# A change to a kernel

A Trainium2 kernel in raw Bass. Each change is traced through the code before it is run; then its result is given, and at the end why.

## The inputs

From the reference program:

~~~python
kernel_name = 'mk_perceiver_d1_seqx_r4_973fd2'
~~~

The reference program's inputs, by name, type and shape:

~~~text
x: float32 [16, 64, 512]
ctx_1024: float32 [16, 1601, 256]
L0_xattn_Wq: float32 [512, 512]
L0_xattn_bq: float32 [512]
L0_xattn_Wk: float32 [256, 512]
L0_xattn_bk: float32 [512]
L0_xattn_Wv: float32 [256, 512]
L0_xattn_bv: float32 [512]
L0_xattn_Wkv_dca: float32 [256, 1024]
L0_xattn_bkv_dca: float32 [1024]
L0_xattn_qn_w: float32 [32]
L0_xattn_qn_b: float32 [32]
L0_xattn_kn_w: float32 [32]
L0_xattn_kn_b: float32 [32]
L0_xattn_kn_dca_w: float32 [32]
L0_xattn_kn_dca_b: float32 [32]
L0_xattn_Wo: float32 [512, 512]
L0_xattn_bo: float32 [512]
L0_attn_Wq: float32 [512, 512]
L0_attn_Wk: float32 [512, 128]
L0_attn_Wv: float32 [512, 128]
L0_attn_Wo: float32 [512, 512]
L0_ffn_w_gate_router: float32 [8, 512]
L0_ffn_w_gate_proj: float32 [8, 192, 512]
L0_ffn_w_up_proj: float32 [8, 192, 512]
L0_ffn_w_down_proj: float32 [8, 512, 192]
~~~

## The kernel

This version passes the check below. Parts that the changes do not touch are left out, as marked.

~~~python
from contextlib import ExitStack
import concourse.bass as bass
from concourse import mybir
ALU = mybir.AluOpType
ACT = mybir.ActivationFunctionType
AX_X = mybir.AxisListType.X
F32 = mybir.dt.float32
F32R = mybir.dt.float32r
U32 = mybir.dt.uint32
I32 = mybir.dt.int32
P = 128
B, SQ, D = 16, 64, 512
SK, DC, DCA = 1601, 256, 16
H, HD = 16, 32
T = B * SQ
NT = T // P
KD = D // P
KC = DC // P
# ... lines 19 to 22 left out
DCA_ROW = 64
PAIRS = H // 2
GROUPS = H // 4
PW = 2 * HD + 1
KV = 4
E_, F = 8, 192
EP = 4
EW = 2 * F
EC = EW // P
# ... lines 32 to 43 left out
        self.nc, self.ctx, self.phase, self.made = nc, ctx, phase, {}
# ... lines 45 to 48 left out
def transposes(pe, bank, src, ident, n=KD):
    for k in range(n):
        last = pe.transpose(bank[:, k * P:(k + 1) * P], src[:, k * P:(k + 1) * P], ident)
    return last
def product(pe, bank, lhs, rhs):
    n = rhs.shape[1]
    for k in range(n):
        last = pe.matmul(bank, lhs[:, k, :], rhs[:, k, :], start=(k == 0), stop=(k == n - 1))
    return last
def split_product(pe, bank, terms, exact=()):
# ... lines 59 to 62 left out
        last = pe.matmul(bank, lhs, rhs, start=(n == 0), stop=(n == len(todo) - 1))
# ... lines 64 to 67 left out
    return nc.scalar.activation(seed, log, ACT.Exp, scale=-0.5)
# ... lines 69 to 75 left out
def load_context(sp, io, g, b, free=None):
    for n, (lo, hi) in enumerate(LANDING):
# ... lines 78 to 82 left out
def prepare(nc, io, g, psum):
    with ExitStack() as ctx:
        def sb(name, shape, dt=F32):
            return ctx.enter_context(nc.sbuf_tensor(name, shape, dt))
        s = Sems(nc, ctx, "prep")
        wk = sb("wk_raw", [P, KC, D])
        wv = sb("wv_raw", [P, KC, D])
        wkd = sb("wkd", [P, KC, D])
        wvd = sb("wvd", [P, KC, D])
        wq = sb("wq", [P, KD, D])
# ... lines 93 to 99 left out
        st = sb("st", [P, NT, 6])
        mv = sb("mv", [P, NT, 2])
        rs = sb("rs", [P, NT])
        rlog = sb("rlog", [P, NT])
        rseed = sb("rseed", [P, NT])
# ... lines 105 to 108 left out
        xn = sb("xn", [P, 2, D])
        xT = sb("xT", [P, 2, KD, P])
# ... lines 111 to 120 left out
        PARTS = ((0, 2), (2, NT))
        def done(i, u):
            return i * 2 + (u + 3)
        def before(i, u):
            return i * 2 + (u + 1)
# ... lines 126 to 171 left out
                def seed(i, u):
                    act.wait_ge(s["qrd"], done(i, u))
                    act.wait_ge(s["qm"], before(i, u))
                    rsqrt_seed(nc, act, qseed[:, u], qlog[:, u], ss[:, u], g.cols[:, 8:9], s["qlog"],
                               done(i, u)).then_inc(s["qseed"], 1)
# ... lines 177 to 232 left out
                def link(ins):
                    chain[0] += 1
                    ins.then_inc(s["chain"], 1)
                    dve.wait_ge(s["chain"], chain[0])
# ... lines 237 to 342 left out
                def turn_x(i, u):
                    pe.wait_ge(s["xn"], done(i, u))
                    pe.wait_ge(s["xe"], before(i, u))
                    transposes(pe, psum[:, u, :], xn[:, u, :], g.ident[:]).then_inc(s["trx"], 1)
# ... lines 347 to 381 left out
def score_maxima(nc, io, g, psum):
    K_BANK, TR_BANK, S_BANK, M_BANK = 0, 1, 2, 4
    ONE = 1
    with ExitStack() as ctx:
        def sb(name, shape, dt=F32):
            return ctx.enter_context(nc.sbuf_tensor(name, shape, dt))
# ... lines 388 to 393 left out
        seed = sb("max_seed", [P, H])
# ... lines 395 to 397 left out
        kT = sb("max_kT", [P, GROUPS, P])
# ... lines 399 to 416 left out
        with nc.Block() as block:
            @block.sync
            def _(sp):
                def chunk(b, c, w):
                    sp.wait_ge(s["krd"], step(b, c))
                    sp.sem_inc(s["gate_sp"], 1)
                    sp.dma_start(y[:, :, 0:w], io["y"][b].rearrange("(k p) t -> p k t", p=P)[:, :, bass.ds(c * P, w)])\
                        .then_inc(s["y"], 16)
# ... lines 425 to 446 left out
                def scores(w, keys):
                    for p in range(PAIRS):
                        lhs = queries[:, p // 2, (p % 2) * P:(p % 2 + 1) * P]
                        last = pe.matmul(psum[:, S_BANK + p // 4, (p % 4) * w:(p % 4 + 1) * w], lhs, keys[:, p // 2, :],
                                         start=True, stop=True)
                    last.then_inc(s["sc"], 1)
                def start(b):
                    pe.wait_ge(s["q"], b * 4 + 4)
                    pe.sem_inc(s["gate"], 1)
# ... lines 456 to 464 left out
                def chunk(b, c, w):
                    n = step(b, c)
                    act.wait_ge(s["krd"], n + ONE)
                    rsqrt_seed(nc, act, seed[0:w], klog[0:w], ss[0:w], g.cols[0:w, 8:9], s["klog"], n).then_inc(s["seed"], 1)
                    act.wait_ge(s["tr"], n)
                    nc.scalar.activation(kT[:, :, 0:w], psum[:, TR_BANK, :].rearrange("p (g t) -> p g t", g=GROUPS)[:, :, 0:w],
                                         ACT.Identity, scale=g.cols[:, 2:3], bias=g.cols[:, 3:4]).then_inc(s["ke"], 1)
# ... lines 472 to 482 left out
            def _(dve):
                links = s["link"]
                def start(b):
                    nc.vector.memset(queries[:], 0.0).then_inc(s["clear"], 1)
                    dve.wait_ge(s["clear"], b + 1)
                    for i in range(4):
                        rows, at = slice(i * HD, (i + 1) * HD), slice(i * SQ, (i + 1) * SQ)
                        nc.vector.tensor_copy(queries[rows, :, at], g.q[rows, :, bass.ds(b * SQ, SQ)]).then_inc(s["q"], 1)
                    nc.vector.memset(best[:, 0], MASKED).then_inc(s["fresh"], 1)
                def chunk(b, c, w):
# ... lines 493 to 524 left out
def cross_attention(nc, io, g, psum):
    K_BANK, V_BANK, TR_BANK, S_BANK, O_BANK = 0, 1, 2, 3, 5
    with ExitStack() as ctx:
        def sb(name, shape, dt=F32):
            return ctx.enter_context(nc.sbuf_tensor(name, shape, dt))
# ... lines 530 to 552 left out
        def done(b, c):
            return b * CH + (CH + c + 1)
        def before(b, c):
            return done(b, c - CH if c == LAST else c - 2 if c >= 2 else c - 3)
# ... lines 557 to 573 left out
        with nc.Block() as block:
            @block.sync
            def _(sp):
                def second_values(b):
                    sp.wait_ge(s["pv"], done(b, -1))
                    sp.dma_start(g.v_last[DCA_ROW:DCA_ROW + DCA, :, PW:2 * PW - 1],
                                 io["vd"][bass.ds(b * DCA, DCA), :].rearrange("t (p n) -> t p n", p=PAIRS))\
                        .then_inc(s["vd"], 16)
                def shifts(b):
# ... lines 583 to 589 stand in the diff
                def batch(b, guarded):
# ... lines 591 to 598 left out
                with sp.If(guard != 0):
                    shifts(0)
                    with sp.Fori(1, B) as b:
                        batch(b, True)
# ... lines 603 to 609 stand in the diff
                act.preload_act_table_set(TABLES)
                for stage in ("yhi", "ke", "ve", "ex", "klog", "kseed"):
                    act.sem_inc(s[stage], CH)
                act.sem_inc(s["oe"], 1)
# ... lines 614 to 628 left out
                def v_evac(b, c):
                    b, c = at(b, c)
                    bank = psum[:, V_BANK, :].rearrange("p (q n) -> p q n", q=PAIRS)
# ... lines 632 to 637 left out
                def seed(b, c):
                    b, c = at(b, c)
                    act.wait_ge(s["krd"], done(b, c))
                    act.wait_ge(s["krs"], before(b, c))
                    rsqrt_seed(nc, act, kseed[:, buf(c)], klog[:, buf(c)], ss[:, buf(c)], g.cols[:, 8:9], s["klog"],
                               done(b, c)).then_inc(s["kseed"], 1)
# ... lines 644 to 649 left out
                def o_evac(b):
# ... lines 651 to 671 left out
                def steps(b, room, guarded):
# ... lines 673 to 689 left out
            def _(pool):
# ... lines 691 to 705 left out
                def normalise(b):
                    pool.wait_ge(s["rc"], b + 1)
                    pool.wait_ge(s["ct"], b + 1)
                    for j in range(2):
                        rows = slice(j * SQ, (j + 1) * SQ)
# ... lines 711 to 732 left out
            def _(dve):
# ... lines 734 to 795 left out
                def steps(b, room, guarded):
# ... lines 797 to 813 left out
            def _(pe):
# ... lines 815 to 835 left out
                def scores(b, c, guarded):
# ... lines 837 to 851 left out
                def weighted(b, c):
# ... lines 853 to 878 left out
                def steps(b, room, guarded):
                    for c in range(CH):
# ... lines 881 to 887 left out
                        if ahead(c, 1, room):
                            scores(b, c + 1, guarded)
                        if c == 2:
# ... lines 891 to 904 stand in the diff
        t1 = sb("t1", [P, 2, D])
        st = sb("sa_st", [P, 2, 6])
        mv = sb("sa_mv", [P, 2, 2])
        rs = sb("sa_rs", [P, 2, 1])
        rlog = sb("sa_rlog", [P, 2, 1])
# ... lines 910 to 923 stand in the diff
        def done(i, u):
# ... lines 925 to 946 stand in the diff
                    act.wait_ge(s["op"], before(i, u))
                    nc.scalar.copy(cx[:, u].rearrange("p (g j) t -> p g j t", g=2),
                                   g.ctxT[:, :, :, bass.ds((i * 2 + u) * P + SQ, P)]).then_inc(s["cx"], 1)
                def seed(i, u):
                    act.wait_ge(s["ba"], done(i, u))
                    act.wait_ge(s["rs"], before(i, u))
                    rsqrt_seed(nc, act, rseed[:, u], rlog[:, u], mv[:, u, 1:2], g.cols[:, 9:10], s["rlog"],
                               done(i, u)).then_inc(s["rseed"], 1)
# ... lines 955 to 999 stand in the diff
                    dve.sem_inc(s[stage], 2)
                dve.wait_ge(s["mask"], 16)
                dve.wait_ge(s["set"], 3)
                def residual(i, u):
                    dve.wait_ge(s["op"], done(i, u))
                    dve.wait_ge(s["x1"], before(i, u))
                    nc.vector.tensor_tensor(t1[:, u], psum[:, OP, :], g.bo[:], ALU.add).then_inc(s["tp"], 1)
                    dve.wait_ge(s["tp"], done(i, u))
                    x = g.x[:, i * 2 + u, :]
                    nc.vector.tensor_tensor(x, x, t1[:, u], ALU.add).then_inc(s["x1"], 1)
                def stats(i, u):
                    dve.wait_ge(s["x1"], done(i, u))
                    dve.wait_ge(s["ba"], before(i, u))
                    dve.sem_inc(s["gate"], 1)
# ... lines 1014 to 1016 left out
                    dve.sem_inc(s["gate"], 1)
                    nc.vector.bn_aggr(mv[:, u], st[:, u]).then_inc(s["ba"], 1)
                def norm(i, u):
# ... lines 1020 to 1023 left out
                    dve.wait_ge(s["trx"], before(i, u))
                    nc.vector.tensor_scalar(xn[:, u], g.x[:, i * 2 + u, :], mv[:, u, 0:1], rs[:, u],
                                            ALU.subtract, ALU.mult).then_inc(s["xn"], 1)
# ... lines 1027 to 1036 stand in the diff
                    dve.wait_ge(s["ex"], before(i, u))
                    nc.vector.scalar_tensor_tensor(
                        out=sm[:, u], in0=psum[:, SB:SB + 2, :].rearrange("p a (h t) -> p (a h) t", t=SQ), scalar=SCALE,
# ... lines 1040 to 1044 left out
                    nc.vector.tensor_tensor(sm[:, u], sm[:, u], spread(mx[:, u], SQ), ALU.subtract).then_inc(s["sb"], 1)
                def normalise(i, u):
                    dve.wait_ge(s["pv"], done(i, u))
                    dve.wait_ge(s["co"], before(i, u))
                    for a in range(2):
                        bank = psum[:, PB + a, 0:8 * VW].rearrange("p (h n) -> p h n", n=VW)
# ... lines 1051 to 1054 left out
                    for a in range(2):
                        bank = psum[:, PB + a, 0:8 * VW].rearrange("p (h n) -> p h n", n=VW)
                        last = nc.vector.tensor_tensor(head_view(co[:, u])[:, 8 * a:8 * a + 8, :], bank[:, :, 0:HD],
                                                       spread(ri[:, u, 8 * a:8 * a + 8], HD), ALU.mult)
                    last.then_inc(s["co"], 1)
# ... lines 1060 to 1090 stand in the diff
                    if u:
                        pe.wait_ge(s["xe"], last_one(i, u))
# ... lines 1093 to 1117 stand in the diff
                    pe.wait_ge(s["sm"], last_one(i, u))
# ... lines 1119 to 1147 stand in the diff
                    if u:
                        pe.wait_ge(s["cte"], last_one(i, u))
# ... lines 1150 to 1176 stand in the diff
        def sb(name, shape, dt=F32):
            return ctx.enter_context(nc.sbuf_tensor(name, shape, dt))
# ... lines 1179 to 1185 stand in the diff
        rseed = sb("moe_rseed", [P, NT])
        rtmp = sb("moe_rtmp", [P, NT])
        xn = sb("moe_xn", [P, 2, D])
        xT = sb("moe_xT", [P, 2, KD, P])
        x_hi = sb("moe_xhi", [P, NT, KD, P], F32R)
        x_lo = sb("moe_xlo", [P, NT, KD, P], F32R)
        sc = sb("moe_sc", [P, NT, E_])
# ... lines 1193 to 1196 left out
        ex = sb("moe_ex", [P, NT])
        ex1 = sb("moe_ex1", [P, NT])
# ... lines 1199 to 1216 stand in the diff
            @block.sync
# ... lines 1218 to 1245 stand in the diff
                act.preload_act_table_set(TABLES)
                act.wait_ge(s["ba"], NT)
                rsqrt_seed(nc, act, rseed[:], rlog[:], mv[:, :, 1], g.cols[:, 9:10], s["rlog"], 1).then_inc(s["rseed"], 1)
                for t in range(NT):
                    u = t % 2
                    act.wait_ge(s["trx"], t + 1)
# ... lines 1252 to 1258 stand in the diff
                nc.scalar.activation(ex[:], gap[:], ACT.Exp).then_inc(s["ex"], 1)
                for stage in ("sg", "hhi"):
                    act.sem_inc(s[stage], 2)
# ... lines 1262 to 1276 left out
                        high(i, v, NT - 1)
            @block.vector
# ... lines 1279 to 1289 stand in the diff
                for t in range(NT):
                    if t >= 2:
                        dve.wait_ge(s["trx"], t - 1)
# ... lines 1293 to 1301 left out
                chain = [0]
                def link(ins):
                    chain[0] += 1
                    ins.then_inc(s["chain"], 1)
# ... lines 1306 to 1312 stand in the diff
                for t in range(NT):
                    last = nc.vector.max_index(out=idx[:, t, :], in_max=top[:, t, :], in_values=sc[:, t, :])
# ... lines 1315 to 1321 left out
                for n in range(2):
                    link(nc.vector.tensor_tensor(pick[:, n], iota[:].unsqueeze(1).to_broadcast([P, NT, E_]),
# ... lines 1324 to 1333 stand in the diff
                    dve.wait_ge(s["trh"], chunk(i, v, t - 2))
                    for n in range(2):
# ... lines 1336 to 1341 left out
                def low(i, v, t):
                    dve.wait_ge(s["hhi"], chunk(i, v, t))
                    dve.wait_ge(s["dp"], chunk(i, v, t - 2))
                    nc.vector.tensor_tensor(h_lo[:, t % 2], psum[:, TR + t % 2, 0:EW].rearrange("p (k t) -> p k t", k=EC),
                                            h_hi[:, t % 2].bitcast(F32), ALU.subtract).then_inc(s["hlo"], 1)
                def add(i, v, t):
                    dve.wait_ge(s["dp"], chunk(i, v, t))
# ... lines 1349 to 1385 stand in the diff
                    pe.wait_ge(s["hd"], chunk(i, v, t))
# ... lines 1387 to 1401 stand in the diff
                            if 1 <= t <= NT:
                                down(i, v, t - 1)
                            if t >= 2:
                                down2(i, v, t - 2)
def build(nc, io):
    with ExitStack() as ctx:
        psum = ctx.enter_context(nc.psum_tensor("psum", [P, 8, 512], F32))
        class Shared:
            pass
        g = Shared()
        def sb(stack, name, shape, dt=F32):
# ... lines 1413 to 1425 stand in the diff
                g.guard = sb(xa, "guard", [1, 1], I32)
                g.bk = sb(xa, "bk_sb", [P, D])
# ... lines 1428 to 1441 left out
                g.v_last = sb(xa, "v_last", [P, PAIRS, 2 * PW])
                g.ctx = sb(xa, "ctx_sb", [P, PAIRS, HD])
# ... lines 1444 to 1449 stand in the diff
    import numpy as np
    import concourse.bacc as bacc
# ... lines 1452 to 1461 left out
    rows = np.arange(P)
# ... lines 1463 to 1466 left out
    arrays = {
# ... lines 1468 to 1477 left out
        "select": np.stack([np.ones(P), np.zeros(P), rows < LM, (rows >= DCA_ROW) & (rows < DCA_ROW + DCA)]).reshape(2, 2, P)
                    .swapaxes(0, 1).reshape(2, 2 * P).astype(f32),
# ... lines 1480 to 1488 stand in the diff
        "wd": a["L0_ffn_w_down_proj"].transpose(0, 2, 1).reshape(E_ * F, D),
# ... lines 1490 to 1492 left out
    io = {k[3:]: nc.dram_tensor(k, v.shape, F32, kind="ExternalInput").ap() for k, v in arrays.items()}
# ... lines 1494 to 1499 left out
~~~

## The check

Each version is built for the chip and then run in the instruction-level simulator with its race detector on. The run must end, and the outputs must be finite and agree with the reference within bounds. A version can fail by a data race, a semaphore race, a deadlock, NaN or inf, wrong values, a read of memory that it has not written, or a refusal by the build. The simulator fills memory that was never written with NaN and refuses most reads of bytes that still belong to an earlier tile.

## Change 1, to the kernel above

~~~diff
--- before.py
+++ after.py
@@ -583,7 +583,7 @@
                     if not isinstance(b, int):
                         sp.wait_ge(s["qb"], b * parts(True))
                     sp.dma_start(shift_raw[:], io["shift"][b].rearrange("(s q) n -> s (q n)", s=2)).then_inc(s["shift"], 16)
-                for dst, src in ((g.sa_wq, io["sa_wq"]), (g.sa_wk, io["sa_wk"]), (g.sa_wo, io["sa_wo"])):
+                for dst, src in ((g.sa_wq, io["sa_wq"]), (g.sa_wo, io["sa_wo"])):
                     sp.dma_start(dst[:], src.rearrange("(k p) n -> p k n", p=P)).then_inc(s["sa_w"], 16)
                 second_values(0)
                 sp.dma_start(select_raw[:].rearrange("s n p -> s (n p)"), io["select"]).then_inc(s["select"], 16)
@@ -603,7 +603,7 @@
                 with sp.Else():
                     with sp.Fori(1, B) as b:
                         batch(b, False)
-                sp.wait_ge(s["sa_w"], 48)
+                sp.wait_ge(s["sa_w"], 32)
                 sp.wait_ge(s["select"], 16)
             @block.scalar
             def _(act):
@@ -891,14 +891,23 @@
                             turn_ctx(b)
                 batches(pe, first, steps)
                 turn_ctx(B)
+def load_experts(sp, io, g, e, n):
+    if n < 2:
+        return sp.dma_start(g.raw[:, n, :].rearrange("p (k n) -> p k n", k=KD),
+                            io[("wg", "wu")[n]].rearrange("(k p) n -> p k n", p=P)[:, :, e * EW:(e + 1) * EW])
+    return sp.dma_start(g.raw[:, n, :].rearrange("p (k n) -> p k n", k=EC),
+                        io["wd"][e * EW:(e + 1) * EW, :].rearrange("(k p) n -> p k n", p=P))
+def expert_buffers(nc, stack, v):
+    return [[stack.enter_context(nc.sbuf_tensor(f"{name}_{part}{v}", [P, k, n], F32R, side="right")) for part in ("hi", "lo")]
+            for name, k, n in (("wg", KD, EW), ("wu", KD, EW), ("wd", EC, D))]
 def self_attention(nc, io, g, psum):
     VW = HD + 1
-    OP, TR, QB, KB, SB, PB = 0, 1, 2, 3, 4, 6
+    OP, TR, QB, KV_BANK, SB, PB = 0, 1, 2, 3, 4, 6
     with ExitStack() as ctx:
         def sb(name, shape, dt=F32):
             return ctx.enter_context(nc.sbuf_tensor(name, shape, dt))
         s = Sems(nc, ctx, "sa")
-        wo, wq, wk, wo2 = g.wo, g.sa_wq, g.sa_wk, g.sa_wo
+        wo, wq, wo2 = g.wo, g.sa_wq, g.sa_wo
         wv = sb("sa_wv", [P, KD, P])
         mask = sb("mask", [P, SQ])
         cx = sb("cx", [P, 2, KD, P])
@@ -910,14 +919,15 @@
         rseed = sb("sa_rseed", [P, 2, 1])
         rtmp = sb("sa_rtmp", [P, 2, 1])
         xn = sb("sa_xn", [P, 2, D])
-        xT = sb("sa_xT", [P, 2, KD, P])
+        xT = sb("sa_xT", [P, 2, KD, P + SQ])
         qT = sb("sa_qT", [P, 2, GROUPS, P])
-        kT = sb("sa_kT", [P, 2, KV, 2, 4, SQ])
-        vv = sb("sa_v", [P, 2, KV, VW])
+        wk = sb("sa_wk", [P, KD, P])
+        kT = sb("sa_kT", [P, 2, 2, KV, SQ])
+        vv = sb("sa_v", [P, 2, 2, KV, 2, VW])
         sm = sb("sa_s", [P, 2, H, SQ])
         mx = sb("sa_mx", [P, 2, H])
-        pr = sb("sa_p", [P, 2, H, P])
-        pT = sb("sa_pT", [P, 2, H, P])
+        pr = sb("sa_p", [P, 2, H, SQ])
+        pT = sb("sa_pT", [P, 2, PAIRS, P])
         ri = sb("sa_ri", [P, 2, H])
         co = sb("sa_o", [P, 2, D])
         cT = sb("sa_oT", [P, 2, KD, P])
@@ -925,22 +935,40 @@
             return i * 2 + (u + 3)
         def before(i, u):
             return i * 2 + (u + 1)
+        def rounds(eng, steps):
+            with eng.Fori(0, NT // 2 - 1) as i:
+                steps(i, True)
+            steps(NT // 2 - 1, False)
         def last_one(i, u):
             return i * 2 + (u + 2)
         with nc.Block() as block:
             @block.sync
             def _(sp):
                 sp.dma_start(mask[:], io["mask"]).then_inc(s["mask"], 16)
-                sp.dma_start(wv[:], io["sa_wv"].rearrange("(k p) n -> p k n", p=P)).then_inc(s["wv"], 16)
+                for dst, src in ((wk, io["sa_wk"]), (wv, io["sa_wv"])):
+                    sp.dma_start(dst[:], src.rearrange("(k p) n -> p k n", p=P)).then_inc(s["wkv"], 16)
+                for n in range(3):
+                    load_experts(sp, io, g, 0, n).then_inc(s["raw"], 16)
+                    sp.wait_ge(s["raw"], 16 * (n + 1))
             @block.gpsimd
             def _(pool):
-                nc.gpsimd.memset(vv[:], 1.0).then_inc(s["set"], 1)
-                nc.gpsimd.memset(pr[:], 0.0).then_inc(s["set"], 1)
+                nc.gpsimd.memset(vv[:], 0.0).then_inc(s["zero"], 1)
                 nc.gpsimd.memset(kT[:], 0.0).then_inc(s["set"], 1)
+                pool.wait_ge(s["zero"], 1)
+                for b in range(2):
+                    pool.wait_ge(s["set"], b + 1)
+                    nc.gpsimd.memset(vv[b * SQ:(b + 1) * SQ, :, :, :, b, HD].rearrange("p u j v -> p (u j) v"), 1.0).then_inc(s["set"], 1)
+                pool.wait_ge(s["set"], 3)
+                for n, (hi, lo) in enumerate(g.experts[0]):
+                    hi, lo = (w[:].rearrange("p k n -> p (k n)") for w in (hi, lo))
+                    pool.wait_ge(s["raw"], 16 * (n + 1))
+                    nc.gpsimd.tensor_copy(hi, g.raw[:, n, :]).then_inc(s["whi"], 1)
+                    pool.wait_ge(s["whi"], n + 1)
+                    nc.gpsimd.tensor_tensor(lo, g.raw[:, n, :], hi.bitcast(F32), ALU.subtract)
             @block.scalar
             def _(act):
                 act.preload_act_table_set(TABLES)
-                for stage in ("cx", "xe", "qe", "ve", "ex", "pe0", "pe1", "pe2", "pe3", "cte", "rlog", "rseed"):
+                for stage in ("cx", "xe", "qe", "ve", "ex", "pe0", "pe1", "cte", "rlog", "rseed"):
                     act.sem_inc(s[stage], 2)
                 act.wait_ge(s["set"], 3)
                 def ctx_chunk(i, u):
@@ -955,45 +983,62 @@
                 def x_evac(i, u):
                     act.wait_ge(s["trx"], done(i, u))
                     act.wait_ge(s["vp"], before(i, u))
-                    nc.scalar.copy(xT[:, u], psum[:, TR, :].rearrange("p (k t) -> p k t", k=KD)).then_inc(s["xe"], 1)
+                    bank = psum[:, TR, :].rearrange("p (k t) -> p k t", k=KD)
+                    nc.scalar.copy(xT[:, u, :, 0:P], bank)
+                    nc.scalar.copy(xT[:, u, :, P:P + SQ], bank[:, :, 0:SQ]).then_inc(s["xe"], 1)
                 def qv_evac(i, u):
                     act.wait_ge(s["qp"], done(i, u))
                     act.wait_ge(s["sp"], before(i, u))
                     nc.scalar.copy(qT[:, u], psum[:, QB, :].rearrange("p (g t) -> p g t", g=GROUPS)).then_inc(s["qe"], 1)
                     act.wait_ge(s["vp"], done(i, u))
                     act.wait_ge(s["pv"], before(i, u))
-                    nc.scalar.copy(vv[:, u, :, 0:HD], psum[:, OP, 0:P].rearrange("p (h d) -> p h d", h=KV)).then_inc(s["ve"], 1)
+                    bank = psum[:, KV_BANK, P:3 * P].rearrange("p (r v d) -> p r v d", r=2, v=KV)
+                    for b in range(2):
+                        rows = slice(b * SQ, (b + 1) * SQ)
+                        for r in range(2):
+                            last = nc.scalar.copy(vv[rows, u, b ^ r, :, b, 0:HD], bank[rows, r])
+                    last.then_inc(s["ve"], 1)
                 def exps(i, u):
                     act.wait_ge(s["sb"], done(i, u))
-                    act.wait_ge(s["pt3"], before(i, u))
-                    for j in range(2):
-                        rows = slice(j * SQ, (j + 1) * SQ)
-                        last = nc.scalar.activation(pr[rows, u, :, rows], sm[rows, u], ACT.Exp)
-                    last.then_inc(s["ex"], 1)
+                    act.wait_ge(s["pt1"], before(i, u))
+                    nc.scalar.activation(pr[:, u], sm[:, u], ACT.Exp).then_inc(s["ex"], 1)
                 def p_evac(i, u, n):
                     act.wait_ge(s[f"pt{n}"], done(i, u))
                     act.wait_ge(s["pv"], before(i, u))
                     nc.scalar.copy(pT[:, u, 4 * n:4 * n + 4, :],
-                                   psum[:, (QB, KB)[n % 2], :].rearrange("p (h t) -> p h t", h=4)).then_inc(s[f"pe{n}"], 1)
+                                   psum[:, (QB, KV_BANK)[n], :].rearrange("p (h t) -> p h t", h=4)).then_inc(s[f"pe{n}"], 1)
                 def o_evac(i, u):
                     act.wait_ge(s["trc"], done(i, u))
                     act.wait_ge(s["op2"], before(i, u))
                     nc.scalar.copy(cT[:, u], psum[:, TR, :].rearrange("p (k t) -> p k t", k=KD)).then_inc(s["cte"], 1)
-                with act.Fori(0, NT // 2) as i:
-                    for u in range(2):
-                        ctx_chunk(i, u)
-                    for u in range(2):
-                        seed(i, u)
-                    for u in range(2):
-                        x_evac(i, u)
+                for u in range(2):
+                    ctx_chunk(0, u)
+                seed(0, 0)
+                seed(0, 1)
+                x_evac(0, 0)
+                x_evac(0, 1)
+                def steps(i, more):
                     for u in range(2):
                         qv_evac(i, u)
+                    if more:
+                        for u in range(2):
+                            ctx_chunk(i + 1, u)
                     for u in range(2):
                         exps(i, u)
-                        for n in range(4):
-                            p_evac(i, u, n)
-                    for u in range(2):
-                        o_evac(i, u)
+                    for n in range(2):
+                        p_evac(i, 0, n)
+                    if more:
+                        seed(i + 1, 0)
+                    for n in range(2):
+                        p_evac(i, 1, n)
+                    o_evac(i, 0)
+                    if more:
+                        seed(i + 1, 1)
+                    o_evac(i, 1)
+                    if more:
+                        x_evac(i + 1, 0)
+                        x_evac(i + 1, 1)
+                rounds(act, steps)
             @block.vector
             def _(dve):
                 for stage in ("tp", "x1", "bs", "ba", "rn1", "rn2", "rs", "xn", "ke", "sm", "mx", "sb", "ri", "co", "x2"):
@@ -1027,10 +1072,10 @@
                 def keys(i, u):
                     dve.wait_ge(s["kp"], done(i, u))
                     dve.wait_ge(s["sp"], before(i, u))
-                    bank = psum[:, KB, :].rearrange("p (h b t) -> p h b t", h=KV, b=2)
-                    for n in range(4):
+                    bank = psum[:, KV_BANK, 0:P].rearrange("p (j t) -> p j t", j=2)
+                    for n in range(KV):
                         rows = slice(n * HD, (n + 1) * HD)
-                        last = nc.vector.tensor_copy(kT[rows, u, :, :, n, :], bank[rows])
+                        last = nc.vector.tensor_copy(kT[rows, u, :, n, :], bank[rows])
                     last.then_inc(s["ke"], 1)
                 def softmax(i, u):
                     dve.wait_ge(s["sp"], done(i, u))
@@ -1060,31 +1105,43 @@
                 def residual2(i, u):
                     dve.wait_ge(s["op2"], done(i, u))
                     x = g.x[:, i * 2 + u, :]
-                    nc.vector.tensor_tensor(x, x, psum[:, OP, :], ALU.add).then_inc(s["x2"], 1)
-                with dve.Fori(0, NT // 2) as i:
-                    for u in range(2):
-                        residual(i, u)
-                    for u in range(2):
-                        stats(i, u)
-                    for u in range(2):
-                        norm(i, u)
+                    nc.vector.tensor_tensor(x, x, psum[:, (OP, PB)[u], :], ALU.add).then_inc(s["x2"], 1)
+                def stats2(i, u):
+                    dve.wait_ge(s["x2"], done(i, u))
+                    dve.sem_inc(s["gate"], 1)
+                    nc.vector.bn_stats(g.st[:, i * 2 + u, :], g.x[:, i * 2 + u, :])
+                def first_half(i, u):
+                    residual(i, u)
+                    stats(i, u)
+                    norm(i, u)
+                first_half(0, 0)
+                first_half(0, 1)
+                def steps(i, more):
                     for u in range(2):
                         keys(i, u)
+                    for u in range(2):
                         softmax(i, u)
+                    if more:
+                        first_half(i + 1, 0)
                     for u in range(2):
                         normalise(i, u)
+                    if more:
+                        first_half(i + 1, 1)
                     for u in range(2):
                         residual2(i, u)
+                    for u in range(2):
+                        stats2(i, u)
+                rounds(dve, steps)
             @block.tensor
             def _(pe):
-                for stage in ("op", "trx", "qp", "kp", "vp", "sp", "pt0", "pt1", "pt2", "pt3", "pv", "trc", "op2"):
+                for stage in ("op", "trx", "qp", "kp", "vp", "sp", "pt0", "pt1", "pv", "trc", "op2"):
                     pe.sem_inc(s[stage], 2)
                 def out_product(i, u):
                     pe.wait_ge(s["cx"], done(i, u))
                     if u:
-                        pe.wait_ge(s["tp"], last_one(i, u))
+                        pe.wait_ge(s["tp"], done(i, 0))
                     else:
-                        pe.wait_ge(s["x2"], last_one(i, u))
+                        pe.wait_ge(s["x2"], last_one(i - 1, 0))
                     product(pe, psum[:, OP, :], cx[:, u], wo[:]).then_inc(s["op"], 1)
                 def turn_x(i, u):
                     pe.wait_ge(s["xn"], done(i, u))
@@ -1093,25 +1150,26 @@
                     else:
                         pe.wait_ge(s["cte"], last_one(i, u))
                     transposes(pe, psum[:, TR, :], xn[:, u, :], g.ident[:]).then_inc(s["trx"], 1)
-                def heads_T(bank, w, u):
-                    for n in range(GROUPS):
-                        for k in range(KD):
-                            last = pe.matmul(psum[:, bank, n * P:(n + 1) * P], w[:, k, n * P:(n + 1) * P], xT[:, u, k, :],
-                                             start=(k == 0), stop=(k == KD - 1))
-                    return last
                 def qkv(i, u):
                     pe.wait_ge(s["xe"], done(i, u))
                     if u:
                         pe.wait_ge(s["qe"], last_one(i, u))
+                    else:
+                        pe.wait_ge(s["pe0"], last_one(i, u))
+                    for n in range(GROUPS):
+                        for k in range(KD):
+                            last = pe.matmul(psum[:, QB, n * P:(n + 1) * P], wq[:, k, n * P:(n + 1) * P], xT[:, u, k, 0:P],
+                                             start=(k == 0), stop=(k == KD - 1))
+                    last.then_inc(s["qp"], 1)
+                    if u:
                         pe.wait_ge(s["ke"], last_one(i, u))
                         pe.wait_ge(s["ve"], last_one(i, u))
                     else:
-                        pe.wait_ge(s["pe2"], last_one(i, u))
-                        pe.wait_ge(s["pe3"], last_one(i, u))
-                        pe.wait_ge(s["tp"], done(i, 1))
-                    heads_T(QB, wq, u).then_inc(s["qp"], 1)
-                    heads_T(KB, wk, u).then_inc(s["kp"], 1)
-                    product(pe, psum[:, OP, 0:P], xT[:, u], wv[:]).then_inc(s["vp"], 1)
+                        pe.wait_ge(s["pe1"], last_one(i, u))
+                    product(pe, psum[:, KV_BANK, 0:P], wk, xT[:, u, :, 0:P]).then_inc(s["kp"], 1)
+                    for r in range(2):
+                        last = product(pe, psum[:, KV_BANK, (r + 1) * P:(r + 2) * P], xT[:, u, :, r * SQ:r * SQ + P], wv[:])
+                    last.then_inc(s["vp"], 1)
                 def scores(i, u):
                     pe.wait_ge(s["qe"], done(i, u))
                     pe.wait_ge(s["ke"], done(i, u))
@@ -1119,29 +1177,33 @@
                     for n in range(GROUPS):
                         for j in range(2):
                             rows = slice(j * SQ, (j + 1) * SQ)
-                            last = pe.matmul(psum[rows, SB + n // 2, (n % 2) * 4 * SQ:(n % 2 + 1) * 4 * SQ],
-                                             qT[:, u, n, rows], kT[:, u, n, j].rearrange("p a t -> p (a t)"),
-                                             start=True, stop=True)
+                            out = psum[rows, SB + n // 2, :].rearrange("p (v b t) -> p v b t", v=KV, b=2)[:, :, n % 2, :]
+                            last = pe.matmul(out, qT[:, u, n, rows], kT[:, u, j], start=True, stop=True)
                     last.then_inc(s["sp"], 1)
                 def turn_probs(i, u):
                     pe.wait_ge(s["ex"], done(i, u))
-                    for n in range(4):
-                        if n >= 2:
-                            pe.wait_ge(s[f"pe{n - 2}"], done(i, u))
-                        elif u:
-                            pe.wait_ge(s[f"pe{n + 2}"], last_one(i, u))
+                    for n in range(2):
+                        if u:
+                            pe.wait_ge(s[f"pe{n}"], last_one(i, u))
+                        elif n == 0:
+                            pe.wait_ge(s["qe"], done(i, 1))
                         else:
-                            pe.wait_ge(s[("qe", "ke")[n]], done(i, 1))
-                        transposes(pe, psum[:, (QB, KB)[n % 2], :],
-                                   pr[:, u, 4 * n:4 * n + 4, :].rearrange("p h t -> p (h t)"), g.ident[:]).then_inc(s[f"pt{n}"], 1)
+                            pe.wait_ge(s["ke"], done(i, 1))
+                            pe.wait_ge(s["ve"], done(i, 1))
+                        transposes(pe, psum[:, (QB, KV_BANK)[n], :],
+                                   pr[:, u, 8 * n:8 * n + 8, :].rearrange("p h t -> p (h t)"), g.ident[:]).then_inc(s[f"pt{n}"], 1)
                 def weighted(i, u):
                     pe.wait_ge(s["ve"], done(i, u))
                     pe.wait_ge(s["co"], last_one(i, u))
-                    for h in range(H):
-                        if h % 4 == 0:
-                            pe.wait_ge(s[f"pe{h // 4}"], done(i, u))
-                        last = pe.matmul(psum[:, PB + h // 8, (h % 8) * VW:(h % 8 + 1) * VW], pT[:, u, h, :],
-                                         vv[:, u, h // 4, :], start=True, stop=True)
+                    if u == 0:
+                        pe.wait_ge(s["x2"], last_one(i, u))
+                    for p in range(PAIRS):
+                        if p % 4 == 0:
+                            pe.wait_ge(s[f"pe{p // 4}"], done(i, u))
+                        for j in range(2):
+                            rows = slice(j * SQ, (j + 1) * SQ)
+                            last = pe.matmul(psum[rows, PB + p // 4, (p % 4) * 2 * VW:(p % 4 + 1) * 2 * VW], pT[:, u, p, rows],
+                                             vv[:, u, j, p % 4].rearrange("p b n -> p (b n)"), start=True, stop=True)
                     last.then_inc(s["pv"], 1)
                 def turn_out(i, u):
                     pe.wait_ge(s["co"], done(i, u))
@@ -1150,27 +1212,43 @@
                     else:
                         pe.wait_ge(s["xe"], done(i, 1))
                     transposes(pe, psum[:, TR, :], co[:, u, :], g.ident[:]).then_inc(s["trc"], 1)
-                def out_product2(i, u):
+                def out_product2(i, u, more):
                     pe.wait_ge(s["cte"], done(i, u))
                     if u:
-                        pe.wait_ge(s["x2"], last_one(i, u))
+                        pe.wait_ge(s["co"], done(i, 1))
+                    elif more:
+                        pe.wait_ge(s["tp"], done(i + 1, 1))
                     else:
-                        pe.wait_ge(s["ve"], done(i, 1))
-                    product(pe, psum[:, OP, :], cT[:, u], wo2[:]).then_inc(s["op2"], 1)
-                pe.wait_ge(s["wv"], 16)
-                with pe.Fori(0, NT // 2) as i:
-                    for stage in (out_product, turn_x):
-                        for u in range(2):
-                            stage(i, u)
-                    for u in range(2):
-                        qkv(i, u)
-                        scores(i, u)
-                    for u in range(2):
-                        turn_probs(i, u)
-                        weighted(i, u)
-                    for stage in (turn_out, out_product2):
-                        for u in range(2):
-                            stage(i, u)
+                        pe.wait_ge(s["tp"], done(i, 1))
+                    product(pe, psum[:, (OP, PB)[u], :], cT[:, u], wo2[:]).then_inc(s["op2"], 1)
+                pe.wait_ge(s["wkv"], 32)
+                pe.wait_ge(s["cx"], done(0, 0))
+                product(pe, psum[:, OP, :], cx[:, 0], wo[:]).then_inc(s["op"], 1)
+                out_product(0, 1)
+                turn_x(0, 0)
+                turn_x(0, 1)
+                def steps(i, more):
+                    qkv(i, 0)
+                    qkv(i, 1)
+                    scores(i, 0)
+                    scores(i, 1)
+                    if more:
+                        out_product(i + 1, 0)
+                    turn_probs(i, 0)
+                    weighted(i, 0)
+                    turn_probs(i, 1)
+                    weighted(i, 1)
+                    turn_out(i, 0)
+                    if more:
+                        out_product(i + 1, 1)
+                    turn_out(i, 1)
+                    out_product2(i, 0, more)
+                    if more:
+                        turn_x(i + 1, 0)
+                    out_product2(i, 1, more)
+                    if more:
+                        turn_x(i + 1, 1)
+                rounds(pe, steps)
 def experts(nc, io, g, psum):
     UP, TR, DN = 2, 4, 6
     with ExitStack() as ctx:
@@ -1179,7 +1257,6 @@
         s = Sems(nc, ctx, "moe")
         wr = sb("wr", [P, KD, E_])
         iota = sb("iota", [P, E_])
-        st = sb("moe_st", [P, NT, 6])
         mv = sb("moe_mv", [P, NT, 2])
         rs = sb("moe_rs", [P, NT])
         rlog = sb("moe_rlog", [P, NT])
@@ -1199,18 +1276,15 @@
         w12 = sb("moe_w12", [P, 2, NT])
         pick = sb("moe_pick", [P, 2, NT, E_])
         wt = sb("moe_wt", [P, NT, E_])
-        raw = sb("moe_raw", [P, 3, KD * EW])
-        wg_hi = sb("wg_hi", [P, 2, KD, EW], F32R)
-        wg_lo = sb("wg_lo", [P, 2, KD, EW], F32R)
-        wu_hi = sb("wu_hi", [P, 2, KD, EW], F32R)
-        wu_lo = sb("wu_lo", [P, 2, KD, EW], F32R)
-        wd_hi = sb("wd_hi", [P, 2, EC, D], F32R)
-        wd_lo = sb("wd_lo", [P, 2, EC, D], F32R)
         act_g = sb("moe_g", [P, 2, EW])
         hid = sb("moe_h", [P, 2, EW])
         h_hi = sb("moe_hhi", [P, 2, EC, P], F32R)
         h_lo = sb("moe_hlo", [P, 2, EC, P], F32R)
-        weights = ((wg_hi, wg_lo), (wu_hi, wu_lo), (wd_hi, wd_lo))
+        weights = g.experts + [expert_buffers(nc, ctx, 1)]
+        def flat(w):
+            return w[:].rearrange("p k n -> p (k n)")
+        def split_done(i, v, n):
+            return i * 6 + (v * 3 + n + 4)
         def chunk(i, v, t):
             return i * (2 * NT) + (v * NT + t + 3)
         with nc.Block() as block:
@@ -1218,28 +1292,22 @@
             def _(sp):
                 sp.dma_start(wr[:], io["wr"].rearrange("(k p) n -> p k n", p=P)).then_inc(s["wr"], 16)
                 sp.dma_start(iota[:], io["iota"].partition_broadcast(P)).then_inc(s["wr"], 16)
-                with sp.Fori(0, EP) as e:
-                    for n, name in enumerate(("wg", "wu")):
-                        sp.wait_ge(s["wlo"], e * 3 + (n + 1))
-                        sp.dma_start(raw[:, n, :].rearrange("p (k n) -> p k n", k=KD),
-                                     io[name].rearrange("(k p) n -> p k n", p=P)[:, :, bass.ds(e * EW, EW)])\
-                            .then_inc(s[name], 16)
-                    sp.wait_ge(s["wlo"], e * 3 + 3)
-                    sp.dma_start(raw[:, 2, :].rearrange("p (k n) -> p k n", k=EC),
-                                 io["wd"][bass.ds(e * EW, EW), :].rearrange("(k p) n -> p k n", p=P)).then_inc(s["wd"], 16)
+                for e in range(EP):
+                    for n in range(3):
+                        if e:
+                            sp.wait_ge(s["wlo"], e * 3 + (n + 1))
+                        load_experts(sp, io, g, (e + 1) % EP, n).then_inc(s[f"raw{n}"], 16)
                 for t in range(NT):
                     sp.wait_ge(s["ya"], chunk(1, 1, t))
                     sp.dma_start(io["out"].rearrange("(t p) d -> p t d", p=P)[:, t, :], g.x[:, t, :]).then_inc(s["out"], 16)
                 sp.wait_ge(s["out"], 16 * NT)
             @block.gpsimd
             def _(pool):
-                pool.sem_inc(s["wlo"], 3)
                 with pool.Fori(0, EP // 2) as i:
                     for v in range(2):
-                        for n, (hi, lo) in enumerate(weights):
-                            pool.wait_ge(s["whi"], i * 6 + (v * 3 + n + 1))
-                            nc.gpsimd.tensor_tensor(lo[:, v].rearrange("p k n -> p (k n)"), raw[:, n, :],
-                                                    hi[:, v].rearrange("p k n -> p (k n)").bitcast(F32),
+                        for n, (hi, lo) in enumerate(weights[1 - v]):
+                            pool.wait_ge(s["whi"], split_done(i, v, n))
+                            nc.gpsimd.tensor_tensor(flat(lo), g.raw[:, n, :], flat(hi).bitcast(F32),
                                                     ALU.subtract).then_inc(s["wlo"], 1)
             @block.scalar
             def _(act):
@@ -1252,7 +1320,7 @@
                     if t >= 2:
                         act.wait_ge(s["rp"], t - 1)
                         act.wait_ge(s["xlo"], t - 1)
-                    nc.scalar.copy(xT[:, u], psum[:, u, :].rearrange("p (k t) -> p k t", k=KD)).then_inc(s["xe"], 1)
+                    nc.scalar.copy(xT[:, u], psum[:, TR + u, :].rearrange("p (k t) -> p k t", k=KD)).then_inc(s["xe"], 1)
                     act.wait_ge(s["xe"], t + 1)
                     nc.scalar.copy(x_hi[:, t], xT[:, u]).then_inc(s["xhi"], 1)
                 act.wait_ge(s["gap"], 1)
@@ -1279,11 +1347,9 @@
             def _(dve):
                 for stage in ("hd", "hlo", "ya"):
                     dve.sem_inc(s[stage], 2)
+                dve.sem_inc(s["whi"], 3)
                 for t in range(NT):
-                    nc.vector.bn_stats(st[:, t, :], g.x[:, t, :]).then_inc(s["bs"], 1)
-                for t in range(NT):
-                    dve.wait_ge(s["bs"], t + 1)
-                    nc.vector.bn_aggr(mv[:, t, :], st[:, t, :]).then_inc(s["ba"], 1)
+                    nc.vector.bn_aggr(mv[:, t, :], g.st[:, t, :]).then_inc(s["ba"], 1)
                 dve.wait_ge(s["rseed"], 1)
                 rsqrt_refine(nc, dve, rs[:], rtmp[:], mv[:, :, 1], LN_EPS, rseed[:], s["rn1"], s["rn2"], 1).then_inc(s["rs"], 1)
                 dve.wait_ge(s["rs"], 1)
@@ -1306,7 +1372,7 @@
                     dve.wait_ge(s["chain"], chain[0])
                 dve.wait_ge(s["rp"], NT)
                 dve.wait_ge(s["wr"], 32)
-                link(nc.vector.tensor_copy(sc[:], psum[:, 2, 0:NT * E_].rearrange("p (t e) -> p t e", t=NT)))
+                link(nc.vector.tensor_copy(sc[:], psum[:, DN + 1, 0:NT * E_].rearrange("p (t e) -> p t e", t=NT)))
                 for t in range(NT):
                     last = nc.vector.max(out=top[:, t, :], in_=sc[:, t, :])
                 link(last)
@@ -1324,10 +1390,10 @@
                                                  spread(idf[:, :, n], E_), ALU.is_equal))
                     link(nc.vector.tensor_tensor(pick[:, n], pick[:, n], spread(w12[:, n], E_), ALU.mult))
                 link(nc.vector.tensor_tensor(wt[:], pick[:, 0], pick[:, 1], ALU.add))
-                def weights_high(i, v):
-                    for n, (hi, _) in enumerate(weights):
-                        dve.wait_ge(s[("wg", "wu", "wd")[n]], i * 32 + (v * 16 + 16))
-                        nc.vector.tensor_copy(hi[:, v].rearrange("p k n -> p (k n)"), raw[:, n, :]).then_inc(s["whi"], 1)
+                def weights_high(i, v, n):
+                    dve.wait_ge(s[f"raw{n}"], i * 32 + (v * 16 + 16))
+                    dve.wait_ge(s["dp"], chunk(i, v, -1))
+                    nc.vector.tensor_copy(flat(weights[1 - v][n][0]), g.raw[:, n, :]).then_inc(s["whi"], 1)
                 def hidden(i, v, t):
                     dve.wait_ge(s["sg"], chunk(i, v, t))
                     dve.wait_ge(s["gp"], chunk(i, v, t))
@@ -1349,37 +1415,42 @@
                     nc.vector.tensor_tensor(g.x[:, t, :], g.x[:, t, :], psum[:, DN + t % 2, :], ALU.add).then_inc(s["ya"], 1)
                 with dve.Fori(0, EP // 2) as i:
                     for v in range(2):
-                        weights_high(i, v)
                         for t in range(NT):
                             hidden(i, v, t)
                             if t:
                                 low(i, v, t - 1)
                             if t >= 2:
                                 add(i, v, t - 2)
+                            if 2 <= t < 5:
+                                weights_high(i, v, t - 2)
                         low(i, v, NT - 1)
                         add(i, v, NT - 2)
                         add(i, v, NT - 1)
             @block.tensor
             def _(pe):
-                for t in range(NT):
-                    u = t % 2
+                def turn_x(t):
                     pe.wait_ge(s["xn"], t + 1)
                     if t >= 2:
                         pe.wait_ge(s["xe"], t - 1)
-                    transposes(pe, psum[:, u, :], xn[:, u, :], g.ident[:]).then_inc(s["trx"], 1)
-                    if t == 0:
-                        pe.wait_ge(s["wr"], 32)
+                    transposes(pe, psum[:, TR + t % 2, :], xn[:, t % 2, :], g.ident[:]).then_inc(s["trx"], 1)
+                def router(t):
                     pe.wait_ge(s["xe"], t + 1)
-                    product(pe, psum[:, 2, t * E_:(t + 1) * E_], xT[:, u], wr[:]).then_inc(s["rp"], 1)
+                    product(pe, psum[:, DN + 1, t * E_:(t + 1) * E_], xT[:, t % 2], wr[:]).then_inc(s["rp"], 1)
+                turn_x(0)
+                pe.wait_ge(s["wr"], 32)
+                for t in range(1, NT):
+                    turn_x(t)
+                    router(t - 1)
+                router(NT - 1)
                 for stage in ("gp", "trh", "dp"):
                     pe.sem_inc(s[stage], 2)
+                pe.sem_inc(s["wlo"], 3)
                 pe.wait_ge(s["xlo"], NT)
-                pe.wait_ge(s["chain"], 1)
                 def gate_up(i, v, t):
                     pe.wait_ge(s["hd"], chunk(i, v, t - 2))
-                    for bank, (hi, lo) in ((t % 2, weights[0]), (UP + t % 2, weights[1])):
+                    for bank, (hi, lo) in ((t % 2, weights[v][0]), (UP + t % 2, weights[v][1])):
                         last = split_product(pe, psum[:, bank, 0:EW],
-                                             [(x_hi[:, t, k, :], x_lo[:, t, k, :], hi[:, v, k, :], lo[:, v, k, :])
+                                             [(x_hi[:, t, k, :], x_lo[:, t, k, :], hi[:, k, :], lo[:, k, :])
                                               for k in range(KD)])
                     last.then_inc(s["gp"], 1)
                 def down(i, v, t):
@@ -1387,15 +1458,18 @@
                     pe.wait_ge(s["hlo"], chunk(i, v, t - 2))
                     transposes(pe, psum[:, TR + t % 2, :], hid[:, t % 2, :], g.ident[:], EC).then_inc(s["trh"], 1)
                 def down2(i, v, t):
+                    wd_hi, wd_lo = weights[v][2]
                     pe.wait_ge(s["hhi"], chunk(i, v, t))
                     pe.wait_ge(s["hlo"], chunk(i, v, t))
                     pe.wait_ge(s["ya"], chunk(i, v, t - 2))
+                    if v == 0 and t == 1:
+                        pe.wait_ge(s["chain"], 1)
                     split_product(pe, psum[:, DN + t % 2, :],
-                                  [(h_hi[:, t % 2, k, :], h_lo[:, t % 2, k, :], wd_hi[:, v, k, :], wd_lo[:, v, k, :])
+                                  [(h_hi[:, t % 2, k, :], h_lo[:, t % 2, k, :], wd_hi[:, k, :], wd_lo[:, k, :])
                                    for k in range(EC)]).then_inc(s["dp"], 1)
                 with pe.Fori(0, EP // 2) as i:
                     for v in range(2):
-                        pe.wait_ge(s["wlo"], i * 6 + (v * 3 + 6))
+                        pe.wait_ge(s["wlo"], split_done(i, v, -1))
                         for t in range(NT + 2):
                             if t < NT:
                                 gate_up(i, v, t)
@@ -1413,13 +1487,14 @@
             return stack.enter_context(nc.sbuf_tensor(name, shape, dt))
         g.x = sb(ctx, "x_sb", [P, NT, D])
         g.ident = sb(ctx, "ident_sb", [P, P])
+        g.st = sb(ctx, "x_stats", [P, NT, 6])
         g.cols = sb(ctx, "cols_sb", [P, 10])
+        moe = ctx.enter_context(ExitStack())
         with ExitStack() as out_ctx:
             g.bo = sb(out_ctx, "bo_sb", [P, D])
             g.ctxT = sb(out_ctx, "ctxT", [P, 2, 2, T + SQ])
             g.wo = sb(out_ctx, "xa_wo", [P, KD, D])
             g.sa_wq = sb(out_ctx, "sa_wq", [P, KD, D])
-            g.sa_wk = sb(out_ctx, "sa_wk", [P, KD, D])
             g.sa_wo = sb(out_ctx, "sa_wo", [P, KD, D])
             g.landed = [out_ctx.enter_context(nc.semaphore(f"context_{n}")) for n in range(len(LANDING))]
             with ExitStack() as xa:
@@ -1444,6 +1519,8 @@
                 prepare(nc, io, g, psum)
                 score_maxima(nc, io, g, psum)
                 cross_attention(nc, io, g, psum)
+            g.raw = moe.enter_context(nc.sbuf_tensor("expert_raw", [P, 3, KD * EW], F32, side="right"))
+            g.experts = [expert_buffers(nc, moe, 0)]
             self_attention(nc, io, g, psum)
         experts(nc, io, g, psum)
 def kernel(**inputs):
@@ -1480,9 +1557,9 @@
         "ident": np.eye(P, dtype=f32),
         "mask": np.where(np.arange(SQ)[None] <= rows[:, None] % SQ, 0.0, MASKED).astype(f32),
         "iota": np.arange(E_, dtype=f32),
-        "sa_wq": a["L0_attn_Wq"],
-        "sa_wk": np.repeat(a["L0_attn_Wk"].reshape(D, KV, 1, HD), 4, 2).reshape(D, D),
-        "sa_wv": a["L0_attn_Wv"], "sa_wo": a["L0_attn_Wo"],
+        "sa_wq": a["L0_attn_Wq"].reshape(D, KV, 4, HD).swapaxes(1, 2).reshape(D, D),
+        "sa_wk": a["L0_attn_Wk"], "sa_wv": a["L0_attn_Wv"],
+        "sa_wo": a["L0_attn_Wo"].reshape(KV, 2, 2, HD, D).transpose(1, 0, 2, 3, 4).reshape(D, D),
         "wr": a["L0_ffn_w_gate_router"].T,
         "wg": a["L0_ffn_w_gate_proj"].transpose(2, 0, 1).reshape(D, E_ * F),
         "wu": a["L0_ffn_w_up_proj"].transpose(2, 0, 1).reshape(D, E_ * F),
~~~

### Trace

**Step 1. Hunks in order.**
- `sa_wk` leaves the early loads, and the `sa_w` wait drops from 48 to 32.
- `load_experts` and `expert_buffers` are new. Bank 3 becomes `KV_BANK`, and `wk` is local.
- `xT` grows to 192 columns. `kT`, `vv`, `pr` and `pT` change shape.
- Sync loads `wk`/`wv` on `wkv` and three raw expert weight blocks on `raw`. Pool does the fills and the first expert split.
- ACT: double copy into `xT`, V read from bank 3, one exp, two `p_evac`, pipelined rounds.
- DVE: `keys` reads bank 3 columns 0:128, `residual2` uses bank 0 or 6, and `stats2` is new.
- PE: new `qkv`, `scores`, `turn_probs`, `weighted`, `out_product2` and order.
- Experts: statistics from `g.st`, two weight sets, raw reload, `whi`/`wlo` counts, router banks 4, 5 and 7.
- Build: `g.st` is new, and `g.raw` and `g.experts` are on the right side. Host: permuted `sa_wq`/`sa_wo`, compact `sa_wk`.

**Step 2. Loads and fills.** `sa_w` now has two DMAs, 2·16 = 32, matching its wait. `wkv` gets 32 and PE waits for the full 32. `raw` has one DMA in flight at a time, since sync waits `16 * (n + 1)` after each. Pool zeroes `vv` (`zero` = 1) and `kT` (`set` = 1). The two fills of ones then raise `set` to 2 and 3, each after its wait. ACT and DVE wait for 3. `pr` no longer needs zeros, because the exp writes all of `pr[:, u]`.

**Step 3. Do the head permutations agree?** The new `sa_wq` order is (g, v). `scores` for group n writes bank `SB + n // 2` at (v, b = n % 2), so the slot is 8a + 2v + b, with original head 4v + 2a + b. `sa_wo.reshape(KV, 2, 2, ...)` transposed by (1, 0, 2) is (a, v, b), the same order. `kT` is block diagonal: rows n·32 hold only `kT[rows, u, :, n, :]`.

For V, r = 1 uses token columns 64..191, that is blocks 1 and 0. Row half b then holds block b^r and is stored in `vv[rows, u, b ^ r, :, b, 0:HD]`. In `weighted`, rows of `pT` are (b, key), and `vv[:, u, j, p % 4]` has block j in both halves. Slot pair p is v = p % 4. The values agree.

**Step 4. Does the pipelined order deadlock?** `done` is 2i+u+3, with initial counts of 2. At i = 0, PE runs `qkv`, `scores`, then `out_product(1, 0)`, which needs `x2` ≥ 2 (initial) and `cx` ≥ 5. ACT gives the latter after `qv_evac(0, ·)`. DVE's `first_half(1, 0)` needs `op` ≥ 5 and the seed that ACT issues after `p_evac(0, 0, ·)`. Those need only `ex`, already produced.

`weighted(0, 1)` needs `co` ≥ 3, from `normalise(0, 0)`, which follows that half. `out_product(1, 1)` needs `tp` ≥ 5. `first_half(1, 1)` then takes `op` = 6, ACT's `seed(1, 1)` follows `o_evac(0, 0)`, and `out_product2(0, 0)` needs `tp` ≥ 6. Then `turn_x(1, 0)` needs `cte` ≥ 4, given by `o_evac(0, 1)`. A middle trip only adds 2 to each value. At i = 3 the `more` parts vanish and `tp` ≥ 10 is already met. There is no cycle.

**Step 5. Banks 0, 1, 2, 6.** Bank 0: `out_product(i + 1, 0)` follows `residual2(i - 1, 0)` through `x2` ≥ 2i+2, and `out_product2(i, 0)` follows `residual(i + 1, 1)` through `tp`. Bank 6: `out_product2(i, 1)` waits for `co` done(i, 1), and `weighted(i + 1, 0)` waits for `x2` ≥ 2i+4. Bank 1 alternates on `xe` and `cte`. Bank 2 alternates on `qe` and `pe0`. All are closed by waits.

**Step 6. Bank 3.** `qkv` writes K: `product(pe, psum[:, KV_BANK, 0:P], wk, ...).then_inc(s["kp"], 1)`. Directly behind it PE runs eight matmuls into `psum[:, KV_BANK, (r + 1) * P:(r + 2) * P]`, the same 2 KiB bank over all 128 partitions, ending in `vp`. Between `kp` and `vp` there is no PE wait.

What holds DVE's read? `keys` waits `s["kp"]` done(i, u) and `s["sp"]` before(i, u). At (0, 0) these are `kp` ≥ 3 and `sp` ≥ 1; the second is met from the start. DVE has finished `first_half(0, 1)` by then or soon after, so `bank[rows]` may be read from bank 3 columns 0:128 while PE writes columns 128:384. At (0, 1), `kp` ≥ 4 and `sp` ≥ 2 are equally weak, and DVE is idle there. At i = 3 the pattern is unchanged.

Disjoint columns do not save this. The Trainium skill's PSUM page says a TensorE write against a VectorE read in one bank and 32-partition quadrant raises a collision, disjoint columns included, and tells authors to guard by bank.

**Step 7. A second pair on bank 3.** `qv_evac` reads `bank[rows, r]` after `vp` ≥ done(i, u), with no wait on `ke`. Nothing orders this ACT read against DVE's four `tensor_copy` reads of the same bank. The same page counts ScalarE-read with VectorE-read as a collision. The old code kept K in bank 3 and V in bank 0, so both pairs are new.

**Step 8. Accumulation bits in bank 3.** Each group is finished before the next `start=True`. That start clears bits and leaves data, so K survives. Values stand.

**Step 9. Experts.** Pool's last subtract into `lo` and DVE's `bn_stats` into `g.st` carry no increment. Their consumers are in the next Block, whose boundary code is not printed. The old phases rely on Block boundaries for `g.x` too, but there `x2` was incremented, so this remains a lesser doubt.

`wlo` gets 3 from PE. Pool's first increment lies causally after that, through `gp`, `hidden` and `whi`. Sync at e = 1 needs 4, 5 and 6. PE at v = 1 needs 6, and `split_done(0, 1, -1)` is 6. `weights_high(0, 0, 0)` writes set 1 with `raw0` ≥ 16. At v = 1 it writes set 0 after `dp` ≥ 10, the last `down2` of v = 0. Bank 7 is reused only after `chain` ≥ 1 at t = 1.

**Step 10. Space.** The right side holds 18 KiB of raw and 36 KiB for one weight set. The printed self-attention tensors and the shared ones on the left side come to roughly 125 KiB; with the right side's 54 KiB that is still below the limit of about 208 KiB.

**Step 11. Weighing.** Arithmetic, counts and order hold. The outstanding fault is bank 3: `keys` is released by `kp` while PE goes on writing the bank, and ACT and DVE then read it unordered. It is met in the first round. The forecast is a data race as a PSUM bank conflict. The remaining doubt is whether the detector judges by bank or by bytes, since the bytes are disjoint.

Verdict before the run: it fails with a data race (chance of passing: 36 in 100).

### Result

The version failed with a data race.

~~~text
PsumBankConflict: PSUM bank conflict (core 0): DVE READ(psum) and the earlier PE WRITE(psum) both use PSUM bank 3, partitions 0-31, and nothing orders them: the earlier instruction is PE instruction #7682 and engine DVE is only synchronized with PE instructions through #7674.
Prior Instruction I-7591 :  PE Matmult out=[dt.float32@psum_set+1792:[[4096, 128], [1, 128]]] in=[dt.float32@sa_wv_set+384:[[512, 128], [1, 128]], dt.float32@sa_xT_set+640:[[1536, 128], [1, 128]]] start_tensor_calc=False stop_tensor_calc=True tile_size=(128, 128) tile_position=(0, 0)  update:S[sa_vp]++1
Current Instruction I-7309 : DVE TensorCopy wait:S[sa_sp]>=R[DVE_tmp_7306] out=[dt.float32@sa_kT_set:[[1024, 32], [256, 2], [1, 64]]] in=[dt.float32@psum_set+1536:[[4096, 32], [1, 128]]] 
~~~

## Trying a fix

Step 6 found this read: `keys` reads bank 3, released by `kp` (PE through #7674), while PE #7682, the eighth V matmul and the one raising `vp`, still writes it. Step 7 adds ACT's unordered read. A `ve` wait orders both, as `low` does with `hhi`.

~~~diff
--- before.py
+++ after.py
@@ -1071,5 +1071,5 @@
                                             ALU.subtract, ALU.mult).then_inc(s["xn"], 1)
                 def keys(i, u):
-                    dve.wait_ge(s["kp"], done(i, u))
+                    dve.wait_ge(s["ve"], done(i, u))
                     dve.wait_ge(s["sp"], before(i, u))
                     bank = psum[:, KV_BANK, 0:P].rearrange("p (j t) -> p j t", j=2)
~~~

`ve` follows ACT's V reads, which follow `vp`, so PE's writes and ACT's reads of bank 3 precede `keys`. `qv_evac(i, u)` needs nothing from `keys(i, u)`; for u = 1 PE needs only `ke` of u = 0, so no cycle forms. `ve` starts at 2, like `kp`, so the count stands. PE still waits for `ke` before rewriting the bank. The residual risk is a later fault hidden until now, such as the unincremented Pool write or left-out lines in the experts. Chance of passing: 82 in 100.

The patched version passed the check.

The passing run bears out that `ve` orders the reported pair, and it met no later fault. That `ve` also orders ACT's reads before `keys` follows from the printed waits, since no run reported that pair. The patched version was not run on a chip. The patch cures the fault and keeps the shared bank. It gives up any overlap of `keys` with the V product and V evacuation. No printed line waits for `kp` now. "PE needs only `ke` of u = 0" is too narrow: `qkv(i, 1)` also waits for `xe`, `qe` and `ve`.

## Why change 1 failed

The rule comes from the message and the Trainium skill's PSUM page: access is ordered by bank and quadrant, not by bytes. Before the change K had bank 3 and V had bank 0, and `kp` rode on the last matmul that `qkv(i, u)` put into bank 3, so it was enough to release `keys`.

A chip would be exposed too: that page measured PE-write against VectorE-read collisions at disjoint columns, with error 1004 and wrong read data. This kernel on a chip: not run.

The trace in hindsight. Step 6 decided it. The result settles step 11's doubt, "by bank or by bytes": by bank.

Step 4 is false in "Those need only `ex`, already produced": `p_evac` waits `s[f"pt{n}"]` and `s["pv"]`, and `turn_probs` behind `pt` also waits `qe`, `ke` and `ve`. No cycle follows from that.

Step 7's second pair, ACT against DVE on bank 3, is real in the printed waits, but no run reported it. The patched version orders it with the same wait.

Step 9's doubt on the increment-free Pool subtract and `bn_stats` rested on unprinted Block code; the patch leaves those lines alone and the patched version passed.

To carry over. When a change packs two matmul products into one PSUM bank, check, for each bank and 32-partition quadrant, that the reader of the first product is ordered against the PE writes of the second: either the reader waits for the last of them, or PE waits for the reader before the first of them. Check also that two engines that read the same bank and quadrant are ordered. Disjoint columns do not help.
